# A change to a kernel

A Trainium2 kernel in Tile. Each change is traced through the code before it is run; then its result is given, and at the end why.

## The inputs

From the reference program:

~~~python
kernel_name = 'mk_gnn_resnorm_d4_gnn_r32_29bca6'
~~~

The reference program's inputs, by name, type and shape:

~~~text
x: float32 [3125, 128]
src: int32 [100000]
dst: int32 [100000]
edge_attr_32: float32 [100000, 32]
edge_attr_64: float32 [100000, 64]
edge_weight: float32 [100000]
L0_gnn_msg_w1: float32 [320, 128]
L0_gnn_msg_b1: float32 [128]
L0_gnn_ln1_g: float32 [128]
L0_gnn_ln1_b: float32 [128]
L0_gnn_msg_w2: float32 [128, 128]
L0_gnn_msg_b2: float32 [128]
L0_gnn_upd_w1: float32 [256, 128]
L0_gnn_upd_b1: float32 [128]
L0_gnn_ln2_g: float32 [128]
L0_gnn_ln2_b: float32 [128]
L0_gnn_upd_w2: float32 [128, 128]
L0_gnn_upd_b2: float32 [128]
L1_gnn_beta: float32 [1]
L1_gnn_eps: float32 [1]
L2_gnn_W1: float32 [160, 256]
L2_gnn_b1: float32 [256]
L2_gnn_g1: float32 [256]
L2_gnn_be1: float32 [256]
L2_gnn_W2: float32 [256, 128]
L2_gnn_b2: float32 [128]
L2_gnn_Wu: float32 [256, 128]
L2_gnn_bu: float32 [128]
L2_gnn_gu: float32 [128]
L2_gnn_beu: float32 [128]
L3_gnn_W: float32 [128, 256]
L3_gnn_b: float32 [128]
~~~

## The kernel

This version passes the check below. Parts that the changes do not touch are left out, as marked.

~~~python
# ... lines 1 to 5 stand in the diff
from concourse import mybir
from concourse.bass import ds
from concourse._compat import with_exitstack
F32 = mybir.dt.float32
BF = mybir.dt.bfloat16
I32 = mybir.dt.int32
I16 = mybir.dt.int16
F16 = mybir.dt.float16
AF = mybir.ActivationFunctionType
OP = mybir.AluOpType
# ... lines 16 to 18 left out
D = 128
NW = 25
NP = NW * 128
NPX = NP + 128
NT = 782
LAST = E - 128 * (NT - 1)
NG = 98
HT = 4
NH = 196
NQ = 391
WIN = 64
EPS = 1e-5
# ... lines 31 to 34 left out
def mid(ap, n):
    return ap[:, None, :].to_broadcast([ap.shape[0], n, ap.shape[1]])
def last(ap, n):
    return ap[:, :, None].to_broadcast([ap.shape[0], ap.shape[1], n])
def pn(t):
    return LAST if t == NT - 1 else 128
def half_tiles(h):
    return range(h * HT, min(NT, h * HT + HT))
def pair_tiles(q):
    return range(2 * q, min(NT, 2 * q + 2))
@with_exitstack
def gnn_kernel(ctx, tc, a, out):
    nc = tc.nc
    ctx.enter_context(tc.manual_schedule())
    V, S, T, G, SP = nc.vector, nc.scalar, nc.tensor, nc.gpsimd, nc.sync
    def pool(name, bufs=1, space=None, stack=ctx):
        kw = {} if space is None else {"space": space}
        return stack.enter_context(tc.tile_pool(name=name, bufs=bufs, **kw))
    P = pool("persist")
    DR = pool("dram", space=bass.MemoryType.DRAM)
    tab0 = DR.tile([NPX, 3 * D], F32, name="tab0")
# ... lines 56 to 61 stand in the diff
    lrow = DR.tile([NG, 1024], BF, name="lrow")
    erow = DR.tile([NG, 1024], F32, name="erow")
    accd = [DR.tile([NPX, D + 1], F32, name=f"accd{k}") for k in range(NACC)]
    def flat(d, c0, n, p=128):
        return bass.AP(tensor=d.tensor, offset=d.offset + c0, ap=[[0, p], [1, n]])
    ji = P.tile([128, 128], I32, name="ji")
    G.iota(ji, pattern=[[1, 128]], base=0, channel_multiplier=-1)
    iota_row = P.tile([128, 128], F32, name="iota_row")
    G.iota(iota_row, pattern=[[1, 128]], base=0, channel_multiplier=0, allow_small_or_imprecise_dtypes=True)
    iota_col = P.tile([128, 1], F32, name="iota_col")
    G.iota(iota_col, pattern=[[1, 1]], base=0, channel_multiplier=1, allow_small_or_imprecise_dtypes=True)
    ident = P.tile([128, 128], F32, name="ident")
    V.tensor_scalar(ident, ji, 0.0, None, op0=OP.is_equal)
    ident16 = P.tile([128, 128], F16, name="ident16")
    V.tensor_scalar(ident16, ji, 0.0, None, op0=OP.is_equal)
    ident_bf = P.tile([128, 128], BF, name="ident_bf")
    V.tensor_scalar(ident_bf, ji, 0.0, None, op0=OP.is_equal)
# ... lines 79 to 96 left out
    rel = P.tile([128, NT], F32, name="rel")
# ... lines 98 to 101 left out
    baserow = P.tile([1, NH], I32, name="baserow")
    SP.dma_start(baserow, bass.AP(tensor=a["dst_r"].tensor, offset=a["dst_r"].offset, ap=[[0, 1], [512, NH]]))
# ... lines 104 to 113 left out
        SP.dma_start(based, bass.AP(tensor=a["dst_r"].tensor, offset=a["dst_r"].offset, ap=[[0, 128], [512, NH]]))
# ... lines 115 to 124 left out
        V.tensor_scalar(ti, src_i, 127, None, op0=OP.bitwise_and)
        V.tensor_copy(l_f, ti)
        ti2 = W.tile([128, NT], I32, name="ti2")
        V.tensor_scalar(ti2, src_i, 7, None, op0=OP.arith_shift_right)
# ... lines 129 to 141 left out
        V.tensor_tensor(lst, dst_f, dstn_f, op=OP.not_equal)
        V.scalar_tensor_tensor(rell, rel, 1.0, lst, op0=OP.add, op1=OP.mult)
# ... lines 144 to 150 left out
        V.tensor_scalar(li, src_r, 127, None, op0=OP.bitwise_and)
# ... lines 152 to 165 left out
        V.tensor_tensor(dp_f, dr_f, dp_f0, op=OP.not_equal)
# ... lines 167 to 169 left out
        V.tensor_tensor(dp_f, dr_f, dp_f0, op=OP.is_lt)
# ... lines 171 to 182 left out
        V.tensor_scalar(e_c, w_c, beta, None, op0=OP.mult)
        V.tensor_reduce(mn, e_c, axis=AX.X, op=OP.min)
# ... lines 185 to 192 left out
        V.tensor_scalar(e_c, w_c, beta, emin, op0=OP.mult, op1=OP.subtract)
# ... lines 194 to 200 left out
    def centered(pl, dst, src, k, n):
        mu = pl.tile([128, 1], F32, name="mu")
        V.tensor_reduce(mu[:k], src, axis=AX.X, op=OP.add)
        V.tensor_scalar(mu[:k], mu[:k], -1.0 / n, None, op0=OP.mult)
        V.tensor_scalar(dst, src, mu[:k], None, op0=OP.add)
    def transpose_nodes(psp, dst, src):
        for i0 in range(0, NW, 4):
            k = min(4, NW - i0)
            ps = psp.tile([128, 512], F32, name="ps")
            for j in range(k):
                T.transpose(ps[:, j * 128:(j + 1) * 128], src[:, i0 + j, :], ident)
# ... lines 212 to 217 stand in the diff
            S.activation(r, var, AF.Sqrt, bias=eps_c[:p])
            V.reciprocal(r, r)
# ... lines 220 to 231 stand in the diff
        mv = wk.tile([128, 4, 2], F32, name="mv")
        for j in range(k):
            V.bn_stats(st6[:, j, :], src[:, j, :])
            V.bn_aggr(mv[:, j, :], st6[:, j, :])
        rs = rstd(wk, mv[:, :k, 1], k, newton)
# ... lines 237 to 245 stand in the diff
    stab = P.tile([128, NW], F32, name="stab")
    V.memset(stab, 0.0)
    for k in range(NACC):
        SP.dma_start(accd[k].rearrange("(i p) d -> p i d", p=128),
# ... lines 250 to 256 stand in the diff
    idx_all = P.tile([128, NT], I32, name="idx_all")
    srcp = P.tile([128, NT], F32, name="srcp")
    pw = P.tile([128, 1], F32, name="pw")
    pwi = P.tile([128, 1], F32, name="pwi")
    for t, sg in ((pw, -1.0), (pwi, 1.0)):
        pe = P.tile([128, 1], F32, name="pe" if sg < 0 else "pei")
        V.tensor_scalar(pe, iota_col, sg * 8388608.0, (127.0 - sg * 63.0) * 8388608.0, op0=OP.mult, op1=OP.add)
        V.tensor_copy(t.bitcast(I32), pe)
    spare = P.tile([128, 1], F32, name="spare")
    V.tensor_scalar(spare, iota_col, float(NP), None, op0=OP.add)
    V.tensor_scalar(srcp, src_f, spare, None, op0=OP.subtract)
    nl_f = P.tile([128, NT], F32, name="nl_f")
    V.tensor_scalar(nl_f, l_f, -1.0, None, op0=OP.mult)
    ip1 = P.tile([128, NT], F32, name="ip1")
    V.tensor_scalar(ip1, i_f, 1.0, None, op0=OP.add)
# ... lines 272 to 274 left out
    with ExitStack() as st:
        WP = pool("w0", stack=st)
        wk = pool("wk0", bufs=2, stack=st)
        g1 = load_row(WP, "l0_g1", D)
        b1 = load_row(WP, "l0_b1", D)
        sgn = WP.tile([128, D], F32, name="sgn")
        V.tensor_scalar(sgn, g1, 0.0, None, op0=OP.is_ge)
        V.tensor_scalar(sgn, sgn, 2.0, -1.0, op0=OP.mult, op1=OP.add)
        ag = P.tile([128, D], F32, name="ag")
        V.tensor_tensor(ag, g1, sgn, op=OP.mult)
# ... lines 285 to 291 left out
        V.tensor_scalar(le, cr, 16.0, None, op0=OP.is_le)
        bp = P.tile([128, D], F32, name="bp")
        V.tensor_tensor(bp, b1, le, op=OP.mult)
        V.tensor_scalar(le, le, 1.0, 16.0, op0=OP.subtract, op1=OP.mult)
        V.tensor_tensor(le, le, ag, op=OP.mult)
        V.tensor_tensor(bp, bp, le, op=OP.add)
        w1 = WP.tile([128, 2, D], F32, name="w1")
# ... lines 299 to 311 left out
        for k in range(6):
            wr = P.tile([128, 2, D], F32, name=f"wr{k}")
            SP.dma_start(wr[64:128], Wc)
            wrs.append(wr)
        b1c = WP.tile([128, D], F32, name="b1c")
        centered(wk, b1c, mb, 128, D)
        V.tensor_tensor(b1c, b1c, sgn, op=OP.mult)
        with ExitStack() as st2:
            psp = pool("ps0", bufs=2, space=bass.MemoryType.PSUM, stack=st2)
            transpose_nodes(psp, xT, xs)
            for i in range(NW):
                ps = psp.tile([128, 3 * D], F32, name="pst")
                T.matmul(ps, xT[:, i * 128:(i + 1) * 128], Wab.rearrange("p k d -> p (k d)"), start=True, stop=True)
                tw = wk.tile([128, 3, D], F32, name="tw")
                psv = ps.rearrange("p (k d) -> p k d", d=D)
                V.tensor_tensor(tw[:, 0:3:2, :], psv[:, 0:3:2, :], mid(b1c, 2), op=OP.add)
# ... lines 328 to 333 stand in the diff
            OH = pool("oh0", bufs=2, stack=st2)
            YB = pool("y0", bufs=1, stack=st2)
            SM = pool("s0", bufs=3, stack=st2)
            PH = pool("ph0", bufs=5, space=bass.MemoryType.PSUM, stack=st2)
            PF = pool("pf0", bufs=1, space=bass.MemoryType.PSUM, stack=st2)
# ... lines 339 to 341 left out
            for y in ybufs:
                V.memset(y[:, :, 2 * D:2 * D + 1], 1.0)
                V.tensor_copy(y[:, :, YW - 1:YW], mid(pw, 2))
            junk = YB.tile([128, HT, 128], F32, name="junk")
            jscr = YB.tile([128, D], F32, name="jscr")
            pmt = PC.tile([128, 2, HT, 2, NW], F32, name="pm")
            pms = [pmt[:, k] for k in range(2)]
            LDS, GS, O1, HS, YS, RS, PSF, PCS = {}, {}, {}, {}, {}, {}, {}, {}
# ... lines 350 to 353 left out
            def load(h):
                n = len(half_tiles(h)) * 128
                c = h * 512
                relT = LD.tile([WIN, 512], BF, name="relT")
                SP.dma_start(relT[:, :n], flat(relrow, c, n, WIN))
                s16 = LD.tile([128, 512], I16, name="s16b")
                SP.dma_start(s16[:, :n], flat(srcrow, c, n))
                er = LD.tile([128, 512], F32, name="erb")
                SP.dma_start(er[:, :n], flat(erow, c, n))
                oe = LD.tile([128, 512], F32, name="oe")
                SP.dma_start(oe[64:128, :n], a["ea64T"][:, c:c + n])
                b = SP.value_load(baserow[0:1, h:h + 1], min_val=0, max_val=NP)
                wr = wrs[h % 6]
                SP.dma_start(wr[0:WIN], tab0[ds(b, WIN), D:3 * D].rearrange("p (k d) -> p k d", d=D))
                LDS[h] = (relT, s16, er, oe, wr)
            def gather(q):
                gt = GP.tile([128, 2, 2 * D], F32, name="gt")
# ... lines 371 to 374 left out
            def one_hots(h):
                relT, s16, er, oe, _ = LDS[h]
                ts = half_tiles(h)
                k, t0 = len(ts), ts[0]
                eq = OH.tile([128, HT, 128], F32, name="eq", bufs=5)
                oh = OH.tile([128, HT, WIN], F32, name="oh", bufs=5)
# ... lines 381 to 385 left out
            def hot_lane(h):
                ts = half_tiles(h)
# ... lines 388 to 394 left out
            def maxima(h):
                ts = half_tiles(h)
                k, t0 = len(ts), ts[0]
                er, eq = LDS.pop(h)[2], O1[h][1]
                gm = SM.tile([128, HT], F32, name="gm", bufs=6)
                df = SM.tile([128, HT], F32, name="df")
# ... lines 401 to 409 left out
            def hidden(q):
                h, o = divmod(q, 2)
                oe, wr = LDS[h][3:5]
                gt = GS.pop(q)
                ph = PH.tile([128, 2, 2 * D], F32, name="ph")
# ... lines 415 to 418 left out
                HS[q] = ph
            def squares(q):
                ph = HS[q]
                h, o = divmod(q, 2)
                if o == 0:
                    VS[h] = SM.tile([128, HT, 2], F32, name="var")
                for j in range(len(pair_tiles(q))):
                    for k in range(2):
                        S.activation(jscr, ph[:, j, k * D:(k + 1) * D], AF.Square, scale=D ** -0.5,
                                     accum_out=VS[h][:, 2 * o + j, k:k + 1])
            def newton(h):
                k = len(half_tiles(h)) * 2
# ... lines 431 to 442 stand in the diff
                y = ybufs[q % 3]
                YS[q] = y
                for j in range(len(pair_tiles(q))):
                    for k in range(2):
                        c = (2 * o + j) * 2 + k
                        yield V.scalar_tensor_tensor(y[:, j, k * D:(k + 1) * D], ph[:, j, k * D:(k + 1) * D],
                                                     r[:, c:c + 1], c_bc, op0=OP.mult, op1=OP.max)
            def sums(q):
                h, o = divmod(q, 2)
                oh, eq = O1[h]
                y = YS.pop(q)
                if o == 0:
                    PSF[h] = PF.tile([128, 2 * WIN], F32, name="psf")
                psf = PSF[h]
                t0, t1 = half_tiles(h)[0], half_tiles(h)[-1]
# ... lines 458 to 471 left out
            def rows_out(q):
# ... lines 473 to 477 left out
                ts = pair_tiles(q)
# ... lines 479 to 516 left out
            def raise_max(h):
# ... lines 518 to 523 left out
                yield V.tensor_reduce(mx, pm[:, :k, 0, :].rearrange("p t i -> p i t"), axis=AX.X, op=OP.max)
                yield V.tensor_tensor(new, old, mx, op=OP.max)
                yield V.tensor_tensor(dd[:, 0:k], pm[:, :k, 0, :], mid(new, k), op=OP.subtract)
                yield V.tensor_tensor(dd[:, k], old, new, op=OP.subtract)
            def exp_max(h):
                k = len(half_tiles(h))
                S.activation(DD[h][:, :k + 1], DD[h][:, :k + 1], AF.Exp)
            def add_sums(h):
                k = len(half_tiles(h))
                pm, dd = pms[h % 2], DD.pop(h)
                yield V.tensor_tensor(dd[:, 0:k], dd[:, 0:k], pm[:, :k, 1, :], op=OP.mult)
                yield V.tensor_tensor(dd[:, k], dd[:, k], stab, op=OP.mult)
# ... lines 536 to 552 stand in the diff
                    at(load, h + 4, NH)
                at(gather, q + 4, NQ)
                at(scatter, q - 8, NQ)
                at(hidden, q + 1, NQ)
                at(exps, q - 3, NQ)
                if o == 0:
                    at(exp_max, h - 5, NH)
                at(rows_out, q - 5, NQ)
                at(squares, q, NQ)
                if o == 0:
                    at(hot_lane, h - 3, NH)
                    weave(at(newton, h - 1, NH),
# ... lines 565 to 572 left out
    def softmax_sums():
        GT = 8
        with ExitStack() as st2:
            LD = pool("ld0s", bufs=5, stack=st2)
            OH = pool("oh0s", bufs=3, stack=st2)
            PL = pool("pl0s", bufs=3, space=bass.MemoryType.PSUM, stack=st2)
            PT = pool("pt0s", bufs=2, space=bass.MemoryType.PSUM, stack=st2)
            PS = pool("ps0s", bufs=1, space=bass.MemoryType.PSUM, stack=st2)
# ... lines 581 to 589 left out
            L, A, B, C = {}, {}, {}, {}
            def span(g):
                return range(g * GT, min(NT, g * GT + GT))
            def load(g):
                n = len(span(g)) * 128
                lT = LD.tile([128, 1024], BF, name="lT")
                SP.dma_start(lT[:, :n], flat(lrow, g * 1024, n))
                L[g] = lT
# ... lines 598 to 647 left out
            def at(f, i):
                if 0 <= i < NG:
                    f(i)
# ... lines 651 to 662 left out
    def nodes0():
        with ExitStack() as st2:
            NB = pool("nb0", stack=st2)
# ... lines 666 to 676 left out
            w2 = NB.tile([128, D], F32, name="w2")
            SP.dma_start(w2, a["l0_w2"])
            agc = NB.tile([128, 2], F32, name="agc")
            pst = psA.tile([128, 512], F32, name="ps")
# ... lines 681 to 710 left out
            for i0 in range(0, NW, 4):
                k = min(4, NW - i0)
                sl = slice(i0 * 128, (i0 + k) * 128)
                ps = psA.tile([128, 512], F32, name="ps")
# ... lines 715 to 721 left out
                ps = psA.tile([128, 512], F32, name="ps")
# ... lines 723 to 726 left out
            for i0 in range(0, NW, 4):
                k = min(4, NW - i0)
                pu = psA.tile([128, 4, D], F32, name="ps")
# ... lines 730 to 734 left out
                var = wk.tile([128, 4], F32, name="var")
# ... lines 736 to 738 left out
                var = rstd(wk, var[:, :k], k, False)
# ... lines 740 to 748 left out
                po = psA.tile([128, 4, D], F32, name="ps")
# ... lines 750 to 752 left out
                V.tensor_tensor(nx[:, :k], po[:, :k], mid(ub2, k), op=OP.add)
# ... lines 754 to 756 left out
                for j in range(k):
                    S.activation(sq, xs[:, i0 + j, :], AF.Square, accum_out=ss[:, j:j + 1])
                S.activation(ss[:, :k], ss[:, :k], AF.Sqrt)
                V.scalar_tensor_tensor(ss[:, :k], ss[:, :k], 1e-12, rsum[:, i0:i0 + k], op0=OP.max, op1=OP.mult)
                V.reciprocal(ss[:, :k], ss[:, :k])
                tw = wk.tile([128, 4, D + 1], F32, name="tw")
                V.tensor_tensor(tw[:, :k, 0:D], xs[:, i0:i0 + k], last(ss[:, :k], D), op=OP.mult)
# ... lines 764 to 774 stand in the diff
                    G.indirect_dma_start(out=gt[:, j, :], out_offset=None, in_=tab1,
                                         in_offset=bass.IndirectOffsetOnAxis(ap=src_i[:, t:t + 1], axis=0))
                A[h] = gt
            def weights(h):
                ts = half_tiles(h)
                k, t0 = len(ts), ts[0]
                df = OH.tile([128, HT], F32, name="df")
                V.tensor_tensor(df[:, :k], e_c[:, t0:t0 + k], A[h][:, :k, D], op=OP.subtract)
# ... lines 783 to 810 stand in the diff
            psA = pool("na1", bufs=2, space=bass.MemoryType.PSUM, stack=st2)
            for i0 in range(0, NW, 4):
                k = min(4, NW - i0)
                ps = psA.tile([128, 4, D], F32, name="ps")
                for j in range(k):
                    T.transpose(ps[:, j, :], accT[:, 0, (i0 + j) * 128:(i0 + j + 1) * 128], ident)
                nx = wk.tile([128, 4, D], F32, name="nx")
                V.scalar_tensor_tensor(nx[:, :k], xs[:, i0:i0 + k], eps1, ps[:, :k], op0=OP.mult, op1=OP.add)
                ln_windows(wk, nx, xs, i0, k)
                px = psA.tile([128, 512], F32, name="px")
                for j in range(k):
                    T.transpose(px[:, j * 128:(j + 1) * 128], xs[:, i0 + j, :], ident)
                S.activation(xT[:, i0 * 128:(i0 + k) * 128], px[:, :k * 128], AF.Copy)
                for j in range(k):
                    i = i0 + j
                    pp = psA.tile([128, 2 * D], F32, name="pp")
                    T.matmul(pp, xT[:, i * 128:(i + 1) * 128], w1, start=True, stop=True)
                    tf = wk.tile([128, 2 * D], F32, name="tf")
                    V.tensor_tensor(tf, pp, b1c, op=OP.add)
                    tw = wk.tile([128, 4 * D], F16, name="tw")
                    S.activation(tw[:, 0:2 * D], tf, AF.Copy)
                    V.tensor_tensor(tw[:, 2 * D:], tf, tw[:, 0:2 * D], op=OP.subtract)
                    SP.dma_start(tab2[i * 128:(i + 1) * 128, :], tw)
            V.memset(accT[:, 0], 0.0)
    def weights2(stk):
        WP = pool("w2", stack=stk)
        with tc.tile_pool(name="wk2", bufs=1) as wk, \
                tc.tile_pool(name="pw2", bufs=1, space=bass.MemoryType.PSUM) as pw:
            w1 = WP.tile([128, 2 * D], F32, name="w1")
            SP.dma_start(w1, a["l2_w1"][0:128, :])
            centered(wk, w1, w1, 128, 2 * D)
            b1c = WP.tile([128, 2 * D], F32, name="b1c")
# ... lines 843 to 851 stand in the diff
            V.tensor_reduce(mx[:, 0:1], mx, axis=AX.X, op=OP.max)
            pb = pw.tile([1, 128], F32, name="pb")
            T.transpose(pb, mx[:, 0:1], ident)
# ... lines 855 to 859 left out
            sc = wk.tile([128, 1], F32, name="sc")
            V.reciprocal(sc, pb2)
            for t in (w1, b1c, W1b):
# ... lines 863 to 892 stand in the diff
                    G.indirect_dma_start(out=gt[:, j, :], out_offset=None, in_=tab2,
                                         in_offset=bass.IndirectOffsetOnAxis(ap=src_i[:, t:t + 1], axis=0))
                GS[h] = gt
            def hidden(h):
                eaT = LDS.pop(h)
# ... lines 898 to 904 stand in the diff
            def squares(h):
                var = SM.tile([128, HT], F32, name="var")
# ... lines 907 to 942 stand in the diff
                    S.activation(xh[:, j:j + 2], xh[:, j:j + 2], AF.Gelu)
            def sums(h):
                xh, oh = XS.pop(h), OS.pop(h)
                ts = half_tiles(h)
                psf = PF.tile([128, 2, WIN], F32, name="psf")
                for q in range(2):
                    for j, t in enumerate(ts):
                        p = pn(t)
                        T.matmul(psf[:, q], xh[:p, j, q * D:(q + 1) * D], oh[:p, j, :],
                                 start=(t == ts[0]), stop=(t == ts[-1]))
# ... lines 953 to 982 stand in the diff
            psA = pool("na2", bufs=2, space=bass.MemoryType.PSUM, stack=st2)
            psB = pool("nb2p", bufs=2, space=bass.MemoryType.PSUM, stack=st2)
            w2 = NB.tile([128, 2, D], F32, name="w2")
            SP.dma_start(w2, a["l2_w2"].rearrange("(k p) d -> p k d", p=128))
# ... lines 987 to 990 left out
            for k in range(2):
                centered(wk, Wu[:, k, :], Wu[:, k, :], 128, D)
            bu = NB.tile([1, D], F32, name="bu")
            SP.dma_start(bu, a["l2_bu"])
            centered(wk, bu, bu, 1, D)
# ... lines 996 to 999 left out
            V.tensor_tensor(W3[:, 0, :], W3[:, 0, :], W3[:, 1, :], op=OP.subtract)
            b3 = load_row(NB, "l3_b", D)
            aggT = NB.tile([128, NP], F32, name="aggT")
            for i0 in range(0, NW, 4):
                k = min(4, NW - i0)
# ... lines 1005 to 1011 stand in the diff
            for i0 in range(0, NW, 4):
                k = min(4, NW - i0)
                pu = psA.tile([128, 4, D], F32, name="ps")
# ... lines 1015 to 1019 left out
                var = wk.tile([128, 4], F32, name="var")
                sq = wk.tile([128, D], F32, name="sq")
                for j in range(k):
                    S.activation(sq, pu[:, j, :], AF.Square, scale=D ** -0.5, accum_out=var[:, j:j + 1])
                var = rstd(wk, var[:, :k], k, True)
# ... lines 1025 to 1034 left out
                S.activation(xT[:, i0 * 128:(i0 + k) * 128], px[:, :k * 128], AF.Copy)
                tw = wk.tile([128, 4, D], F32, name="tw")
                for j0 in range(0, k, 2):
# ... lines 1038 to 1041 left out
                        T.matmul(pp[:, j - j0].rearrange("p a d -> p (a d)"), xT[:, i * 128:(i + 1) * 128],
                                 W3.rearrange("p a d -> p (a d)"), start=True, stop=True)
                    S.activation(tw[:, j0:j0 + jn], pp[:, :jn, 1, :], AF.Copy)
# ... lines 1045 to 1050 stand in the diff
            OH = pool("oh3", bufs=3, stack=st2)
            PH = pool("ph3", bufs=2, space=bass.MemoryType.PSUM, stack=st2)
            PB = pool("pb3", bufs=2, space=bass.MemoryType.PSUM, stack=st2)
            PF = pool("pf3", bufs=3, space=bass.MemoryType.PSUM, stack=st2)
# ... lines 1055 to 1057 left out
            LDS, GS, SC, OS, RW, PSF = {}, {}, {}, {}, {}, {}
            def load(h):
                n = len(half_tiles(h)) * 128
                pr = LD.tile([128, 512], BF, name="pr")
                SP.dma_start(pr[:, :n], flat(penrow, h * 512, n))
                LDS[h] = pr
            def gather(h):
                gt = GP.tile([128, HT, D], F32, name="gt")
# ... lines 1066 to 1069 left out
            def turn(h):
                gt = GS.pop(h)
                ph = PH.tile([128, 512], F32, name="ph")
# ... lines 1073 to 1075 left out
            def scan(h):
                nonlocal state
                ts = half_tiles(h)
                k, t0 = len(ts), ts[0]
                n = k * 128
                sc = OH.tile([128, 512], F32, name="sc", bufs=4)
                V.tensor_tensor_scan(sc[:, :n], LDS.pop(h)[:, :n], GS.pop(h)[:, :n], state, OP.add, OP.max)
                state = sc[:, n - 1:n]
                oh = OH.tile([128, HT, WIN], F32, name="oh")
# ... lines 1085 to 1087 left out
            def back(h):
                sc = SC.pop(h)
                k = len(half_tiles(h))
                pb = PB.tile([128, HT, D], F32, name="pb")
                for j in range(k):
                    T.transpose(pb[:, j, :], sc[:, j * 128:(j + 1) * 128], ident)
                rw = OH.tile([128, HT, D], F32, name="rw")
                S.activation(rw[:, :k], pb[:, :k], AF.Copy)
                RW[h] = rw
            def pick(h):
                rw, oh = RW.pop(h), OS.pop(h)
                ts = half_tiles(h)
                psf = PF.tile([128, WIN], F32, name="psf")
                for j, t in enumerate(ts):
                    p = pn(t)
# ... lines 1103 to 1109 stand in the diff
                    f(i)
            for s_ in range(-4, NH + 5):
                at(load, s_ + 3)
                at(gather, s_ + 4)
                at(turn, s_ + 1)
                at(back, s_ - 1)
# ... lines 1116 to 1122 stand in the diff
            for i0 in range(0, NW, 4):
                k = min(4, NW - i0)
                ps = psA.tile([128, 4, D], F32, name="ps")
                for j in range(k):
                    T.transpose(ps[:, j, :], accT[:, 0, (i0 + j) * 128:(i0 + j + 1) * 128], ident)
                nx = wk.tile([128, 4, D], F32, name="nx")
                V.tensor_tensor(nx[:, :k], R3[:, i0:i0 + k], ps[:, :k], op=OP.add)
                V.tensor_tensor(nx[:, :k], nx[:, :k], last(maskc[:, i0:i0 + k], D), op=OP.mult)
                V.tensor_tensor(nx[:, :k], nx[:, :k], xs[:, i0:i0 + k], op=OP.add)
                ot = wk.tile([128, 4, D], F32, name="ot")
                ln_windows(wk, nx, ot, 0, k)
                if i0 + k == NW:
                    SP.dma_start(out[i0 * 128:N, :], ot[:N - i0 * 128, 0, :])
                else:
                    SP.dma_start(out[i0 * 128:(i0 + k) * 128, :].rearrange("(i p) d -> p i d", p=128), ot[:, :k])
# ... lines 1138 to 1152 left out
    def put(dst, reg, val, op):
        V.tensor_tensor(dst[:, ds(reg, 1)], dst[:, ds(reg, 1)], val, op=op)
# ... lines 1155 to 1161 left out
    def gen0():
        with ExitStack() as st2:
            K = pool("gk0", stack=st2)
            B = pool("gb0", stack=st2)
            PS = pool("gp0", space=bass.MemoryType.PSUM, stack=st2)
# ... lines 1167 to 1170 left out
            def body(t, n):
# ... lines 1172 to 1177 left out
                eaT = B.tile([64, 128], F32, name="eaT")
# ... lines 1179 to 1181 left out
                ph = PS.tile([128, 2 * D], F32, name="ph")
# ... lines 1183 to 1185 left out
                var = B.tile([128, 2], F32, name="var")
# ... lines 1187 to 1194 left out
                yt = transposed(B, PS, y, 2)
                for e in range(n):
                    s_ = V.value_load(sr[:, e:e + 1], min_val=0, max_val=NP - 1)
                    d_ = V.value_load(dr[:, e:e + 1], min_val=0, max_val=NP - 1)
# ... lines 1199 to 1210 left out
    def gen1():
        with ExitStack() as st2:
            B = pool("gb1", stack=st2)
            PS = pool("gp1", space=bass.MemoryType.PSUM, stack=st2)
            def body(t, n):
                dr = B.tile([1, 128], I32, name="dr")
                SP.dma_start(dr, flat_row(a["dst_r"], t))
                gs = fetch(B, "gs", tab1, D + 1, index(B, "si", "src_c", t))
                pc = B.tile([128, 1], F32, name="pc")
                V.tensor_copy(pc, e_c[:, ds(t, 1)])
                V.tensor_tensor(pc, pc, gs[:, D:D + 1], op=OP.subtract)
                S.activation(pc, pc, AF.Exp)
                V.tensor_scalar(gs, gs, pc, None, op0=OP.mult)
                yt = transposed(B, PS, gs, 1)
                for e in range(n):
# ... lines 1226 to 1232 stand in the diff
            def body(t, n):
                dr = B.tile([1, 128], I32, name="dr")
                SP.dma_start(dr, flat_row(a["dst_r"], t))
                eaT = B.tile([32, 128], F32, name="eaT")
                SP.dma_start(eaT, a["ea32T"][:, ds(t * 128, 128)])
                gs = fetch(B, "gs", tab2, 4 * D, index(B, "si", "src_c", t), F16)
                ph = PS.tile([128, 2 * D], F32, name="ph")
                T.matmul(ph, ident16, gs[:, 0:2 * D], start=True, stop=False)
                T.matmul(ph, ident16, gs[:, 2 * D:], start=False, stop=False)
                T.matmul(ph, eaT, W1b[0:32], start=False, stop=True)
                var = B.tile([128, 1], F32, name="var")
                xh = B.tile([128, 2 * D], F32, name="xh")
                S.activation(xh, ph, AF.Square, scale=(2 * D) ** -0.5, accum_out=var)
                rs = rstd(B, var, 1, True, eps=epss)
                V.scalar_tensor_tensor(xh, ph, rs[:, 0:1], g1, op0=OP.mult, op1=OP.mult)
                V.tensor_tensor(xh, xh, be1, op=OP.add)
                S.activation(xh, xh, AF.Gelu)
                yt = transposed(B, PS, xh, 2)
# ... lines 1251 to 1257 stand in the diff
            B = pool("gb3", stack=st2)
            PS = pool("gp3", space=bass.MemoryType.PSUM, stack=st2)
            V.memset(accT[:, 0], -1e38)
            def body(t, n):
                dr = B.tile([1, 128], I32, name="dr")
                SP.dma_start(dr, flat_row(a["dst_r"], t))
                gs = fetch(B, "gs", tab3, D, index(B, "si", "src_c", t))
                yt = transposed(B, PS, gs, 1)
                for e in range(n):
                    d_ = V.value_load(dr[:, e:e + 1], min_val=0, max_val=NP - 1)
                    put(accT[:, 0], d_, yt[:, 0, e:e + 1], OP.max)
            each_tile(body)
    def run(fast):
        if fast:
            edges0()
        else:
# ... lines 1274 to 1287 stand in the diff
    with cmp.Else():
        run(False)
def lay_out(i):
    f = lambda n: np.asarray(i[n])
    cols = lambda v: np.ascontiguousarray(np.pad(v, (0, NT * 128 - E), mode="edge").reshape(NT, 128).T)
# ... lines 1293 to 1330 left out
~~~

## The check

Each version is built for the chip and then run in the instruction-level simulator with its race detector on. The run must end, and the outputs must be finite and agree with the reference within bounds. A version can fail by a data race, a semaphore race, a deadlock, NaN or inf, wrong values, a read of memory that it has not written, or a refusal by the build. The simulator fills memory that was never written with NaN and refuses most reads of bytes that still belong to an earlier tile. Tile gives a tile its slot at its first write; tiles of one tag take their slots in the order in which the code first writes them, while other ready work may be reordered; a deadlock over slots is found when the kernel is built. The race detector takes semaphore waits and drains, with what follows from them, as order. Queue order serves between TensorE's matmuls and transposes, except in the row-tile case below; on another engine it does not order a compute instruction's write after an earlier compute instruction's read, whatever the distance. It also counts as data races, when nothing orders them, two engines on one PSUM bank and 32-partition quadrant, reads included; two matmuls from different row tiles of one tiling mode into one bank and quadrant; and two Pool instructions in which different Q7 cores both read or both write the same 16 partitions, the cores being counted from each operand's start partition. A wait on an engine's compute instruction covers its earlier compute instructions. Most reads of SBUF or PSUM bytes last written under another tensor's name are refused, padding included.

## Change 1, to the kernel above

~~~diff
--- before.py
+++ after.py
@@ -1,5 +1,5 @@
 from contextlib import ExitStack
-from itertools import chain
+from itertools import chain, count
 import numpy as np
 import concourse.bass as bass
 import concourse.tile as tile
@@ -56,6 +56,8 @@
     tab1 = DR.tile([NP, D + 1], F32, name="tab1")
     tab2 = DR.tile([NP, 4 * D], F16, name="tab2")
     tab3 = DR.tile([NP, D], F32, name="tab3")
+    ea3 = DR.tile([4, 32, NT * 128], BF, name="ea3")
+    ohd = DR.tile([128, NH * HT, WIN], F32, name="ohd")
     relrow = DR.tile([NG, 1024], BF, name="relrow")
     penrow = DR.tile([NG, 1024], BF, name="penrow")
     srcrow = DR.tile([NG, 1024], I16, name="srcrow")
@@ -212,6 +214,35 @@
             S.activation(dst[:, i0 * 128:(i0 + k) * 128], ps[:, :k * 128], AF.Copy)
     eps_c = P.tile([128, 1], F32, name="eps_c")
     V.memset(eps_c, EPS)
+    def window_bases():
+        held = {}
+        def base(h):
+            g = h // 8
+            if g not in held:
+                held.clear()
+                n = min(8, NH - g * 8)
+                regs = [V.alloc_register(name=f"base{next(serial)}") for _ in range(n)]
+                V.load(regs, baserow[0:1, g * 8:g * 8 + n])
+                held[g] = [V.snap(r, min_val=0, max_val=NP) for r in regs]
+            return held[g][h % 8]
+        return base
+    def weave(*its):
+        live = [chain(*it) if isinstance(it, list) else it for it in its]
+        while live:
+            for it in list(live):
+                if next(it, it) is it:
+                    live.remove(it)
+    serial = count()
+    def rsqrt(r, var, eps, v, t):
+        yield V.tensor_scalar(v, var, eps, None, op0=OP.add)
+        yield V.tensor_scalar(r.bitcast(I32), v.bitcast(I32), -0.5, 1597463007.0, op0=OP.mult, op1=OP.add)
+        yield V.tensor_tensor(t, r, r, op=OP.mult)
+        yield V.scalar_tensor_tensor(t, t, -0.1875, v, op0=OP.mult, op1=OP.mult)
+        yield V.scalar_tensor_tensor(r, t, 0.5625, r, op0=OP.add, op1=OP.mult)
+        yield V.tensor_tensor(t, r, r, op=OP.mult)
+        yield V.scalar_tensor_tensor(t, t, 64.0 / 9.0, v, op0=OP.mult, op1=OP.mult)
+        yield V.scalar_tensor_tensor(t, t, -10.0 / 3.0, t, op0=OP.add, op1=OP.mult)
+        yield V.scalar_tensor_tensor(r, t, 5.0, r, op0=OP.add, op1=OP.mult)
     def rstd(pl, var, k, newton, p=128, eps=EPS):
         r = pl.tile([128, 8], F32, name="rstd")[:p, :k]
         if not newton:
@@ -220,12 +251,8 @@
             return r
         v = pl.tile([128, 8], F32, name="rstd_v")[:p, :k]
         t = pl.tile([128, 8], F32, name="rstd_t")[:p, :k]
-        V.tensor_scalar(v, var, eps, None, op0=OP.add)
-        V.tensor_scalar(r.bitcast(I32), v.bitcast(I32), -0.5, 1597463007.0, op0=OP.mult, op1=OP.add)
-        for _ in range(3):
-            V.tensor_tensor(t, r, r, op=OP.mult)
-            V.scalar_tensor_tensor(t, t, -0.5, v, op0=OP.mult, op1=OP.mult)
-            V.scalar_tensor_tensor(r, t, 1.5, r, op0=OP.add, op1=OP.mult)
+        for _ in rsqrt(r, var, eps, v, t):
+            pass
         return r
     def ln_windows(wk, src, dst, i0, k, newton=False):
         st6 = wk.tile([128, 4, 6], F32, name="st6")
@@ -237,9 +264,9 @@
         for j in range(k):
             V.tensor_scalar(dst[:, i0 + j, :], src[:, j, :], mv[:, j, 0:1], rs[:, j:j + 1],
                             op0=OP.subtract, op1=OP.mult)
-    accT = P.tile([128, 1, NPX], F32, name="accT")
+    accT = P.tile([128, 2, NPX], F32, name="accT")
     cntrow = P.tile([1, NPX], F32, name="cntrow")
-    V.memset(accT[:, 0], 0.0)
+    V.memset(accT, 0.0)
     V.memset(cntrow, 0.0)
     mtab = P.tile([128, NW], F32, name="mtab")
     V.memset(mtab, 0.0)
@@ -250,7 +277,6 @@
                      zero[:, None, :D + 1].to_broadcast([128, NW + 1, D + 1]))
     SP.dma_start(tab0[NP:NPX, :], zero)
     xT = P.tile([128, NP], F32, name="xT")
-    R3 = P.tile([128, NW, D], F32, name="R3")
     eps1 = P.tile([128, 1], F32, name="eps1")
     SP.dma_start(eps1, bc(a["eps"]))
     V.tensor_scalar(eps1, eps1, 2.0, None, op0=OP.add)
@@ -328,6 +354,7 @@
                 S.activation(tw[:, 1, :], psv[:, 1, :], AF.Copy)
                 SP.dma_start(tab0[i * 128:(i + 1) * 128, :], tw.rearrange("p k d -> p (k d)"))
     def edges0():
+        window_base = window_bases()
         with ExitStack() as st2:
             LD = pool("ld0", bufs=5, stack=st2)
             GP = pool("g0", bufs=5, stack=st2)
@@ -431,12 +458,7 @@
                 var = VS.pop(h).rearrange("p a b -> p (a b)")[:, :k]
                 v, r, t = (SM.tile([128, 2 * HT], F32, name=n)[:, :k] for n in ("nv", "nr", "nt"))
                 RR[h] = r
-                yield V.tensor_scalar(v, var, EPS, None, op0=OP.add)
-                yield V.tensor_scalar(r.bitcast(I32), v.bitcast(I32), -0.5, 1597463007.0, op0=OP.mult, op1=OP.add)
-                for _ in range(3):
-                    yield V.tensor_tensor(t, r, r, op=OP.mult)
-                    yield V.scalar_tensor_tensor(t, t, -0.5, v, op0=OP.mult, op1=OP.mult)
-                    yield V.scalar_tensor_tensor(r, t, 1.5, r, op0=OP.add, op1=OP.mult)
+                return rsqrt(r, var, EPS, v, t)
             def clipped(q):
                 h, o = divmod(q, 2)
                 ph, r = HS.pop(q), RR[h]
@@ -536,17 +558,11 @@
                 yield V.tensor_reduce(stab, dd[:, :k + 1].rearrange("p t i -> p i t"), axis=AX.X, op=OP.add)
             def add_window(h):
                 psf = PSF.pop(h)
-                b = V.value_load(baserow[0:1, h:h + 1], min_val=0, max_val=NP)
+                b = window_base(h)
                 yield V.tensor_tensor(accT[:, 0, ds(b, WIN)], accT[:, 0, ds(b, WIN)], psf[:, 0:WIN], op=OP.add)
                 yield V.tensor_tensor(cntrow[:, ds(b, WIN)], cntrow[:, ds(b, WIN)], psf[0:1, WIN:2 * WIN], op=OP.add)
             def at(f, i, n):
                 return f(i) if 0 <= i < n else iter(())
-            def weave(*its):
-                live = [chain(*it) if isinstance(it, list) else it for it in its]
-                while live:
-                    for it in list(live):
-                        if next(it, it) is it:
-                            live.remove(it)
             for q in range(-8, NQ + 13):
                 h, o = divmod(q, 2)
                 if o == 0:
@@ -764,11 +780,34 @@
                 V.tensor_copy(tw[:, :k, D:D + 1], mtab[:, i0:i0 + k, None])
                 SP.dma_start(tab1[i0 * 128:(i0 + k) * 128, :].rearrange("(i p) d -> p i d", p=128), tw[:, :k])
     def edges1():
+        window_base = window_bases()
         with ExitStack() as st2:
             GP = pool("g1", bufs=8, stack=st2)
-            OH = pool("oh1", bufs=3, stack=st2)
+            OH = pool("oh1", bufs=5, stack=st2)
             PF = pool("pf1", bufs=3, space=bass.MemoryType.PSUM, stack=st2)
             A, B, PSF = {}, {}, {}
+            SPL = pool("sp1", bufs=3, stack=st2)
+            XS = {}
+            ea_in = a["ea32T"].rearrange("r (c n) -> (r c) n", c=4)
+            ea_out = ea3.rearrange("k r (c n) -> (r c) k n", c=4)
+            CW = NT * 32
+            def part(c):
+                return c * 512, min(512, CW - c * 512)
+            def split_load(c):
+                c0, n = part(c)
+                XS[c] = SPL.tile([128, 512], F32, name="xe")
+                SP.dma_start(XS[c][:, :n], ea_in[:, c0:c0 + n])
+            def split(c):
+                c0, n = part(c)
+                x = XS.pop(c)
+                o = SPL.tile([128, 4, 512], BF, name="xo")
+                r = SPL.tile([128, 512], F32, name="xr")
+                S.activation(o[:, 0, :n], x[:, :n], AF.Copy)
+                S.activation(o[:, 3, :n], o[:, 0, :n], AF.Copy)
+                V.tensor_tensor(r[:, :n], x[:, :n], o[:, 0, :n], op=OP.subtract)
+                S.activation(o[:, 1, :n], r[:, :n], AF.Copy)
+                V.tensor_tensor(o[:, 2, :n], r[:, :n], o[:, 1, :n], op=OP.subtract)
+                SP.dma_start(ea_out[:, :, c0:c0 + n], o[:, :, :n])
             def gather(h):
                 gt = GP.tile([128, HT, D + 1], F32, name="gt")
                 for j, t in enumerate(half_tiles(h)):
@@ -783,28 +822,36 @@
                 S.activation(df[:, :k], df[:, :k], AF.Exp)
                 oh = OH.tile([128, HT, WIN], F32, name="oh")
                 V.tensor_tensor(oh[:, :k], mid(iota_row[:, :WIN], k), last(rel[:, t0:t0 + k], WIN), op=OP.is_equal)
+                SP.dma_start(ohd[:, t0:t0 + k], oh[:, :k])
                 B[h] = (oh, df)
             def sums(h):
                 ts = half_tiles(h)
                 k = len(ts)
                 gt, (oh, df) = A.pop(h), B.pop(h)
-                V.tensor_tensor(oh[:, :k], oh[:, :k], last(df[:, :k], WIN), op=OP.mult)
+                ow = OH.tile([128, HT, WIN], F32, name="ow")
+                V.tensor_tensor(ow[:, :k], oh[:, :k], last(df[:, :k], WIN), op=OP.mult)
                 psf = PF.tile([128, WIN], F32, name="psf")
                 for j, t in enumerate(ts):
                     p = pn(t)
-                    T.matmul(psf, gt[:p, j, 0:D], oh[:p, j, :], start=(t == ts[0]), stop=(t == ts[-1]))
+                    T.matmul(psf, gt[:p, j, 0:D], ow[:p, j, :], start=(t == ts[0]), stop=(t == ts[-1]))
                 PSF[h] = psf
             def add_window(h):
-                b = V.value_load(baserow[0:1, h:h + 1], min_val=0, max_val=NP)
+                b = window_base(h)
                 V.tensor_tensor(accT[:, 0, ds(b, WIN)], accT[:, 0, ds(b, WIN)], PSF.pop(h), op=OP.add)
             def at(f, i):
                 if 0 <= i < NH:
                     f(i)
-            for s_ in range(-4, NH + 3):
+            for s_ in range(-4, NH + 4):
                 at(gather, s_ + 4)
                 at(weights, s_)
                 at(sums, s_ - 1)
                 at(add_window, s_ - 2)
+                c = s_ // 4
+                if s_ % 4 == 0 and 0 <= c * 512 < CW:
+                    split_load(c)
+                if s_ % 4 == 2 and c >= 1 and (c - 1) * 512 < CW:
+                    split(c - 1)
+            assert not XS
     def nodes1(w1, b1c):
         with ExitStack() as st2:
             wk = pool("nw1", bufs=2, stack=st2)
@@ -843,9 +890,9 @@
             SP.dma_start(b1c, bc(a["l2_b1"]))
             centered(wk, b1c, b1c, 128, 2 * D)
             W1b = WP.tile([128, 2 * D], F32, name="W1b")
-            V.memset(W1b, 0.0)
-            SP.dma_start(W1b[0:32], a["l2_w1"][128:160, :])
-            centered(wk, W1b[0:32], W1b[0:32], 32, 2 * D)
+            for k in range(4):
+                SP.dma_start(W1b[k * 32:k * 32 + 32], a["l2_w1"][128:160, :])
+            centered(wk, W1b, W1b, 128, 2 * D)
             mx = wk.tile([128, 3], F32, name="mx")
             for k, t in enumerate((w1, b1c, W1b)):
                 V.tensor_reduce(mx[:, k:k + 1], t, axis=AX.X, op=OP.max, apply_absolute_value=True)
@@ -863,30 +910,37 @@
                 V.tensor_scalar(t, t, sc, None, op0=OP.mult)
             epss = WP.tile([128, 1], F32, name="epss")
             V.tensor_scalar(epss, sc, sc, EPS, op0=OP.mult, op1=OP.mult)
-        acc1 = WP.tile([128, NPX], F32, name="acc1")
-        V.memset(acc1, 0.0)
-        accs = [accT[:, 0], acc1]
+            Rb = WP.tile([128, 2, 2 * D], BF, name="Rb")
+            wb = wk.tile([128, 2 * D], BF, name="wb")
+            wr = wk.tile([128, 2 * D], F32, name="wr")
+            V.memset(Rb, 0.0)
+            V.tensor_copy(wb, W1b)
+            V.tensor_copy(Rb[0:96, 0], wb[0:96])
+            V.tensor_tensor(wr, W1b, wb, op=OP.subtract)
+            V.tensor_copy(wb, wr)
+            V.tensor_copy(Rb[0:96, 1], wb[0:96])
+            V.tensor_tensor(wr, wr, wb, op=OP.subtract)
+            V.tensor_copy(Rb[96:128, 1], wr[96:128])
         g1 = load_row(WP, "l2_g1", 2 * D)
         be1 = load_row(WP, "l2_be1", 2 * D)
-        eas = []
-        for k in range(5):
-            ea = WP.tile([128, 512], F32, name=f"ea{k}")
-            V.memset(ea, 0.0)
-            eas.append(ea)
-        return WP, accs, g1, be1, w1, b1c, W1b, epss, eas
-    def edges2(WP, accs, g1, be1, w1, b1c, W1b, epss, eas):
+        return g1, be1, w1, b1c, W1b, Rb, epss
+    def edges2(g1, be1, w1, b1c, W1b, Rb, epss):
+        window_base = window_bases()
         with ExitStack() as st2:
             GP = pool("g2", bufs=5, stack=st2)
-            OH = pool("oh2", bufs=4, stack=st2)
+            OH = pool("oh2", bufs=8, stack=st2)
             SM = pool("s2", bufs=4, stack=st2)
             PH = pool("ph2", bufs=3, space=bass.MemoryType.PSUM, stack=st2)
             PF = pool("pf2", bufs=2, space=bass.MemoryType.PSUM, stack=st2)
-            jscr = WP.tile([128, 2 * D], F32, name="jscr")
+            jscr = SM.tile([128, 2 * D], F32, name="jscr", bufs=1)
             LDS, GS, OS, HS, XS, PSF = {}, {}, {}, {}, {}, {}
             def load(h):
                 n = len(half_tiles(h)) * 128
-                LDS[h] = eas[h % 5]
-                SP.dma_start(LDS[h][0:32, :n], a["ea32T"][:, h * 512:h * 512 + n])
+                LDS[h] = GP.tile([128, 512], BF, name="ea")
+                SP.dma_start(LDS[h][:, :n], ea3.rearrange("k r e -> (k r) e")[:, h * 512:h * 512 + n])
+                OS[h] = OH.tile([128, HT, WIN], F32, name="oh")
+                k = len(half_tiles(h))
+                SP.dma_start(OS[h][:, :k], ohd[:, h * HT:h * HT + k])
             def gather(h):
                 gt = GP.tile([128, HT, 4 * D], F16, name="gt")
                 for j, t in enumerate(half_tiles(h)):
@@ -898,7 +952,8 @@
                 gt = GS.pop(h)
                 ph = PH.tile([128, HT, 2 * D], F32, name="ph")
                 for j in range(len(half_tiles(h))):
-                    T.matmul(ph[:, j, :], eaT[:, j * 128:(j + 1) * 128], W1b, start=True, stop=False)
+                    for q in range(2):
+                        T.matmul(ph[:, j, :], eaT[:, j * 128:(j + 1) * 128], Rb[:, q], start=(q == 0), stop=False)
                     T.matmul(ph[:, j, :], ident16, gt[:, j, 0:2 * D], start=False, stop=False)
                     T.matmul(ph[:, j, :], ident16, gt[:, j, 2 * D:4 * D], start=False, stop=True)
                 HS[h] = ph
@@ -907,36 +962,21 @@
                 for j in range(len(half_tiles(h))):
                     S.activation(jscr, HS[h][:, j, :], AF.Square, scale=(2 * D) ** -0.5, accum_out=var[:, j:j + 1])
                 HS[h] = (HS[h], var)
-            def one_hot(h):
-                ts = half_tiles(h)
-                k, t0 = len(ts), ts[0]
-                oh = OH.tile([128, HT, WIN], F32, name="oh")
-                V.tensor_tensor(oh[:, :k], mid(iota_row[:, :WIN], k), last(rel[:, t0:t0 + k], WIN), op=OP.is_equal)
-                OS[h] = oh
             def newton(h):
-                if not 0 <= h < NH:
-                    return
                 ph, var = HS[h]
                 k = len(half_tiles(h))
                 v, r, t = (SM.tile([128, HT], F32, name=n)[:, :k] for n in ("nv", "nr", "nt"))
                 HS[h] = (ph, r)
-                yield V.tensor_scalar(v, var[:, :k], epss, None, op0=OP.add)
-                yield V.tensor_scalar(r.bitcast(I32), v.bitcast(I32), -0.5, 1597463007.0, op0=OP.mult, op1=OP.add)
-                for _ in range(3):
-                    yield V.tensor_tensor(t, r, r, op=OP.mult)
-                    yield V.scalar_tensor_tensor(t, t, -0.5, v, op0=OP.mult, op1=OP.mult)
-                    yield V.scalar_tensor_tensor(r, t, 1.5, r, op0=OP.add, op1=OP.mult)
+                return rsqrt(r, var[:, :k], epss, v, t)
             def scaled(h):
-                if not 0 <= h < NH:
-                    return
                 ph, r = HS.pop(h)
                 xh = SM.tile([128, HT, 2 * D], F32, name="xh")
                 k = len(half_tiles(h))
                 XS[h] = xh
                 for j in range(k):
                     yield V.scalar_tensor_tensor(xh[:, j, :], ph[:, j, :], r[:, j:j + 1], g1, op0=OP.mult, op1=OP.mult)
-                for j in range(0, k, 2):
-                    yield V.tensor_tensor(xh[:, j:j + 2], xh[:, j:j + 2], mid(be1, 2), op=OP.add)
+                for j in range(k):
+                    yield V.tensor_tensor(xh[:, j], xh[:, j], be1, op=OP.add)
             def gelus(h):
                 xh = XS[h]
                 for j in range(0, len(half_tiles(h)), 2):
@@ -953,30 +993,19 @@
                 PSF[h] = psf
             def add_window(h):
                 psf = PSF.pop(h)
-                b = V.value_load(baserow[0:1, h:h + 1], min_val=0, max_val=NP)
-                for q in range(2):
-                    V.tensor_tensor(accs[q][:, ds(b, WIN)], accs[q][:, ds(b, WIN)], psf[:, q], op=OP.add)
+                b = window_base(h)
+                yield V.tensor_tensor(accT[:, :, ds(b, WIN)], accT[:, :, ds(b, WIN)], psf, op=OP.add)
             def at(f, i):
-                if 0 <= i < NH:
-                    f(i)
+                return f(i) if 0 <= i < NH else iter(())
             for s_ in range(-4, NH + 5):
                 at(load, s_ + 3)
                 at(gather, s_ + 3)
                 at(hidden, s_)
                 at(sums, s_ - 3)
-                at(add_window, s_ - 4)
-                at(one_hot, s_)
-                nw, sc = newton(s_ - 1), scaled(s_ - 2)
-                live = [nw, sc]
-                while live:
-                    for it in list(live):
-                        try:
-                            next(it)
-                        except StopIteration:
-                            live.remove(it)
+                weave(at(newton, s_ - 1), [at(scaled, s_ - 2), at(add_window, s_ - 4)])
+                at(squares, s_)
                 at(gelus, s_ - 2)
-                at(squares, s_)
-    def nodes2(accs):
+    def nodes2(R3):
         with ExitStack() as st2:
             NB = pool("nb2", stack=st2)
             wk = pool("nw2", bufs=2, stack=st2)
@@ -1005,7 +1034,7 @@
                 sl = slice(i0 * 128, (i0 + k) * 128)
                 ps = psA.tile([128, 512], F32, name="ps")
                 for q in range(2):
-                    T.matmul(ps[:, :k * 128], w2[:, q, :], accs[q][:, sl], start=(q == 0), stop=False)
+                    T.matmul(ps[:, :k * 128], w2[:, q, :], accT[:, q, sl], start=(q == 0), stop=False)
                 T.matmul(ps[:, :k * 128], b2, cntrow[:, sl], start=False, stop=True)
                 S.activation(aggT[:, sl], ps[:, :k * 128], AF.Copy)
             V.memset(accT[:, 0], 0.0)
@@ -1045,6 +1074,7 @@
                     V.tensor_tensor(R3[:, i0 + j0:i0 + j0 + jn], pp[:, :jn, 0, :], mid(b3, jn), op=OP.add)
                 SP.dma_start(tab3[i0 * 128:(i0 + k) * 128, :].rearrange("(i p) d -> p i d", p=128), tw[:, :k])
     def edges3():
+        window_base = window_bases()
         with ExitStack() as st2:
             LD = pool("ld3", bufs=4, stack=st2)
             GP = pool("g3", bufs=5, stack=st2)
@@ -1103,7 +1133,7 @@
                     T.matmul(psf, rw[:p, j, :], oh[:p, j, :], start=(t == ts[0]), stop=(t == ts[-1]))
                 PSF[h] = psf
             def add_window(h):
-                b = V.value_load(baserow[0:1, h:h + 1], min_val=0, max_val=NP)
+                b = window_base(h)
                 V.tensor_tensor(accT[:, 0, ds(b, WIN)], accT[:, 0, ds(b, WIN)], PSF.pop(h), op=OP.add)
             def at(f, i):
                 if 0 <= i < NH:
@@ -1116,7 +1146,7 @@
                 at(pick, s_ - 2)
                 at(add_window, s_ - 3)
                 at(scan, s_)
-    def nodes3():
+    def nodes3(R3):
         with ExitStack() as st2:
             wk = pool("nw3", bufs=2, stack=st2)
             psA = pool("na3", bufs=2, space=bass.MemoryType.PSUM, stack=st2)
@@ -1226,7 +1256,7 @@
                     d_ = V.value_load(dr[:, e:e + 1], min_val=0, max_val=NP - 1)
                     put(accT[:, 0], d_, yt[:, 0, e:e + 1], OP.add)
             each_tile(body)
-    def gen2(WP, accs, g1, be1, w1, b1c, W1b, epss, eas):
+    def gen2(g1, be1, w1, b1c, W1b, Rb, epss):
         with ExitStack() as st2:
             B = pool("gb2", stack=st2)
             PS = pool("gp2", space=bass.MemoryType.PSUM, stack=st2)
@@ -1251,7 +1281,7 @@
                 for e in range(n):
                     d_ = V.value_load(dr[:, e:e + 1], min_val=0, max_val=NP - 1)
                     for q in range(2):
-                        put(accs[q], d_, yt[:, q, e:e + 1], OP.add)
+                        put(accT[:, q], d_, yt[:, q, e:e + 1], OP.add)
             each_tile(body)
     def gen3():
         with ExitStack() as st2:
@@ -1274,14 +1304,15 @@
             gen0()
             softmax_sums()
         nodes0()
-        edges1() if fast else gen1()
         with ExitStack() as stk:
+            R3 = pool("r3", stack=stk).tile([128, NW, D], F32, name="R3")
             w = weights2(stk)
-            nodes1(w[4], w[5])
+            edges1() if fast else gen1()
+            nodes1(w[2], w[3])
             edges2(*w) if fast else gen2(*w)
-            nodes2(w[1])
-        edges3() if fast else gen3()
-        nodes3()
+            nodes2(R3)
+            edges3() if fast else gen3()
+            nodes3(R3)
     bad = nc.values_load(flag[0:1, 0:1], min_val=0, max_val=NG * 2)
     with tc.If(bad < 1) as cmp:
         run(True)
~~~

### Trace

1. Hunks in order.
- `window_bases`: VectorE registers loaded eight at a time from `baserow`; `weave` moves up; `rsqrt` has two steps instead of three.
- DRAM tiles `ea3` [4,32,100096] bf16 and `ohd` [128,784,64] fp32.
- `accT` grows to two planes; `acc1` and `eas` go; `R3` moves to pool `r3`.
- `edges1`: `ohd` store, tile `ow`, pool `sp1` with `xe`, `xo`, `xr`, loop one trip longer.
- `weights2`: `W1b` in four copies, `Rb` [128,2,256] bf16; it now runs before `edges1`.
- `edges2`: loads `ea3` and `ohd`, two bf16 matmuls, `oh2` bufs 8, new stage order.
- `nodes2`, `gen2`, `edges3`, `run`: renames and `window_base`.

2. `rsqrt`. With y the seed and s = v·y²: t = -0.1875·s, then r = (0.5625 - 0.1875·s)·y = 0.375·y·(1.5 - 0.5·s), so r = 0.375·y1 with y1 one Newton step. Next t = 0.140625·y1²·(64/9)·v = s1, since 9/64·64/9 = 1. Then t = (s1 - 10/3)·s1 and r = (t + 5)·0.375·y1 = y1·(0.375·s1² - 1.25·s1 + 1.875), the third-order step. A seed error near 3.5% gives about 1.8e-3 after step one, and the cubic step leaves about 2.5·(1.8e-3)³ ≈ 1.5e-8, below fp32 rounding. The arithmetic holds.

3. `ea_in` and `ea_out`. CW = 782·32 = 25024 and 4·25024 = 100096 = NT·128. In `ea3` the r step is 100096 = 4·25024, so "(r c)" merges into 128 rows of step 25024, with k a step of 32·100096. Partition (r,c) of `o` lands in row r, columns c·25024 + c0 onward, the place from which `ea_in` took it. The width of `a["ea32T"]` is set in left-out lines; the old load read up to column 195·512 + 256 = 100096, which agrees.

4. Split loop. 25024 = 48·512 + 448, so chunks 0..48. `split_load(c)` runs at s_ = 4c, last at 192; at s_ = -4, c·512 is negative and is skipped; at 196, 49·512 = 25088 fails the bound. `split(c-1)` runs at s_ = 4c+2: split(0) at 6, split(48) at 198, and `range(-4, NH + 4)` ends at 199. `xe` holds two live tiles (chunk 0 from s_=0 to 6, chunk 1 from 4) of three slots. All four planes of `o[:, :, :n]` are written before the store, so `ea3` is covered whole before `edges2`.

5. Is the split product right? Planes of `ea3`: hi, mid, lo, hi, on partitions 0-31, 32-63, 64-95, 96-127 after "(k r)". `Rb[0:96, 0]` = W_hi, `Rb[96:128, 0]` = 0 from the memset, `Rb[0:96, 1]` = W_mid, `Rb[96:128, 1]` = W_lo. The sum is (hi+mid+lo)·(W_hi+W_mid) + hi·W_lo; the dropped terms are about 2^-24 relative. `Rb` is built after the `sc` scaling of `W1b`, and all 128 rows of `W1b` come from the four DMAs. `centered` works per partition; `gen2` reads `W1b[0:32]`, unchanged in value. The copies start at partitions 0 and 96 with input and output on the same range.

6. Low precision. The matmuls write fp32 PSUM from bf16 operands. The one bf16 result of arithmetic is `V.tensor_tensor(o[:, 2, :n], r, o[:, 1, :n], op=OP.subtract)`, elementwise, with the same form as the fp16 subtract in `nodes1`. On a builder check for this form the Trainium skill does not say; it stays a small open risk.

7. PSUM bits in `hidden`. `ph` is [128,4,256] fp32 = 4 KiB, two banks, j = 0,1 in the first. For j=0: q=0 has `start=True`, then q=1 and two identity matmuls accumulate, the last with stop. The Trainium skill, "PSUM — Partial Sum Buffer", states that matmuls complete in program order and that a first matmul clears bits, not data; group 0 is finished before j=1 clears the bank. Banks: 3·2 + 2·1 = 8, as before.

8. `ohd`. `weights(h)` writes `ohd[:, t0:t0+k]` with t0 = 4h; h = 195 has k = 2, rows 780-781. `load(h)` reads `ohd[:, h*HT:h*HT+k]`, the same rows, so 782-783 are never read. `sums` now multiplies into `ow`, so `oh` is only read after its store is issued. `gen1` skips the store and `gen2` skips the load. The ordering of store and load rests on Tile's tracking of the DRAM tile; how `manual_schedule` treats this is left out of the printed lines, and the accesses go through `DR.tile` names.

9. Slots in `edges2`. `oh`: written in load(h) at s_ = h-3, released by sums(h) at s_ = h+3; at trip s_, tiles s_-3..s_+3 are live, 7 of 8. `ea`: h-3 to h, 4 of 5. `ph`: hidden(s_) comes while s_-1 and s_-2 are live, 3 of 3; the slot reused is that of s_-3, read last by scaled at trip s_-1. `psf`: sums(s_-3) writes while s_-4 awaits `add_window` later in the trip, 2 of 2; the slot of s_-5 was read a trip earlier. `xh`: written at h+2, gelu at h+2 after the weave, summed at h+3. `var`: squares(h) at trip h, newton at h+1. No slot waits on a later instruction.

10. Generator timing. `newton` now runs its body when called: `HS[h]` is (ph, var) from the previous trip. `scaled(s_-2)` pops its entry lazily inside `weave`. In `edges0`, `RR[h]` is set slightly earlier; its readers in the weave are in left-out lines. In `edges2`, `add_window` is a generator drained by `chain`.

11. `accT` plane 1. `V.memset(accT, 0.0)` zeroes both planes before the branch; only layer 2 touches plane 1, and one branch runs. Plane 0 is zeroed at the end of `nodes1`. `accT[:, :, ds(b, WIN)]` is [128,2,64], as `psf` is, with one PSUM input; b + 64 ≤ 3264 < 3328.

12. Registers. Groups 0..24, the last with n = 196 - 192 = 4, columns 192..195. Each group gets fresh names, loaded and used on VectorE. There is no release call: about 196 allocations per layer. If allocation is by liveness, at most 8 to 16 are live; the register count is something the Trainium skill does not say. A refusal here is possible, not shown.

13. SBUF. Removed from layer 2: `acc1` 13312 B (now in `accT`) and `eas` 10240 B. Added: `ea` 5120, four more `oh` 4096, `Rb` 1024: net zero. Layer 0 gains 13312 - 12800 = 512 B. `edges1` gains `sp1` 24576, about 7 KiB of `oh1`, the `w2` weights and plane 1 of `accT`, in a layer of small pools. `edges3` now keeps `w2` open, about 6 KiB more plus plane 1. The total cannot be formed from the printed lines.

14. Weighing. No step reached a certain fault. Possible ones, in order met: a build refusal over registers or space, then a race on register loads or the DRAM round trips. The riskiest new access is the `ea3` load in `edges2`, which would carry NaN if a chunk were missed; `range(-4, NH + 4)` reaching s_ = 198 and `assert not XS` close it. The version is expected to pass.

Verdict before the run: it passes the check (chance of passing: 66 in 100).

### Result

The version passed the check.

## Why change 1 passed

A near version produced NaN or inf:

~~~text
NonfiniteError: ohd_67 has 16384 nan elements, 50%
~~~

From that version to this one:

~~~diff
--- before.py
+++ after.py
@@ -940,5 +940,6 @@
                 SP.dma_start(LDS[h][:, :n], ea3.rearrange("k r e -> (k r) e")[:, h * 512:h * 512 + n])
                 OS[h] = OH.tile([128, HT, WIN], F32, name="oh")
-                SP.dma_start(OS[h], ohd[:, h * HT:h * HT + HT])
+                k = len(half_tiles(h))
+                SP.dma_start(OS[h][:, :k], ohd[:, h * HT:h * HT + k])
             def gather(h):
                 gt = GP.tile([128, HT, 4 * D], F16, name="gt")
~~~

The new round trip through `ohd` is where the near version broke. `ohd` is sized `[128, NH * HT, WIN]`, 196·4 = 784 rows, but only NT = 782 tiles exist. `weights(h)` stores `ohd[:, t0:t0 + k]`, and for h = 195 `half_tiles` gives tiles 780 and 781, so k = 2. Rows 782 and 783 are never written.

The rule comes from the check: never-written memory holds NaN, and a version can fail by a read of it. The near version loaded `ohd[:, h * HT:h * HT + HT]`, rows 780 to 783 at h = 195. That access covers 128·4·64 = 32768 elements, of which the two unwritten rows are 128·2·64 = 16384, or 50%. This matches "ohd_67 has 16384 nan elements, 50%". The message names the tensor, not the instruction, but the counts fit only this last load.

The passing version keeps it right with `k = len(half_tiles(h))` and `SP.dma_start(OS[h][:, :k], ohd[:, h * HT:h * HT + k])`, the same rows as the store. `sums` reads `oh[:p, j, :]` only for j in the half's tiles, so the extra rows fed no matmul, and the near version's load would likely have been harmless on a chip (not run). The kernel before the change had no `ohd`; `one_hot` built `oh[:, :k]` in place.

The trace in hindsight. The forecast was right. Step 8 decided it: "the same rows, so 782-783 are never read", with k = 2 at h = 195. Step 14 named the `ea3` load as riskiest, while the near version broke at the `ohd` load.

Step 3 rested on a left-out width, steps 8 and 10 on left-out lines, step 12 on a register count that is not stated, and step 13 on an SBUF total that could not be formed. The pass settles these for the build and simulator: the bf16 subtract (step 6), register allocation (12), SBUF space (13) and the order of the DRAM round trips (8). The chip is not run.

To carry over. When a change caches per-group results in a DRAM tile padded to a whole number of groups, compare the load's slice with the store's slice on the last, short group: the load may read only rows that have been written, as here, where both use that group's real count.
